# A change to a kernel

A Trainium2 kernel in raw Bass. Each change is traced through the code before it is run; then its result is given, and at the end why.

## The inputs

From the reference program:

~~~python
kernel_name = 'mk_prb_d1_jaxref_r4_0ad9c4'
_drawn_inputs = setup_inputs
def setup_inputs(seed: int=0):
    np.random.seed(seed)
    _w = jnp.asarray
    def _L0_attn_setup():
        import jax, jax.numpy as jnp
        import numpy as np
        NUM_HEADS = 16
        PHI = 1.6180339887
        STRIDE = 4
        LOCAL = 8
        def _strided_allowed(S):
            i = jnp.arange(S)[:, None]
            j = jnp.arange(S)[None, :]
            return (j % STRIDE == 0) | (jnp.abs(i - j) <= LOCAL)
        key = jax.random.key(seed)
        ks = jax.random.split(key, 6)
        B, S, H = (2, 512, 256)
        scale = H ** (-0.5)
        x = jax.random.normal(ks[0], (B, S, H), jnp.float32)
        q_w = jax.random.normal(ks[1], (H, H), jnp.float32) * scale
        k_w = jax.random.normal(ks[2], (H, H), jnp.float32) * scale
        v_w = jax.random.normal(ks[3], (H, H), jnp.float32) * scale
        o_w = jax.random.normal(ks[4], (H, H), jnp.float32) * scale
        o_b = jax.random.normal(ks[5], (H,), jnp.float32) * 0.01
        unity_scale = jnp.asarray(PHI, jnp.float32)
        return {'x': x, 'q_w': q_w, 'k_w': k_w, 'v_w': v_w, 'o_w': o_w, 'o_b': o_b, 'unity_scale': unity_scale}
    _L0_attn_in = _L0_attn_setup()
    def _L0_ffn_setup():
        import jax, jax.numpy as jnp
        import numpy as np
        FP8_MAX = 448.0
        key = jax.random.key(seed)
        k_x, k_w, k_b = jax.random.split(key, 3)
        B, S, IN, OUT = (4, 2048, 256, 256)
        x = jax.random.normal(k_x, (B, S, IN), dtype=jnp.float32)
        w_fp32 = jax.random.normal(k_w, (OUT, IN), dtype=jnp.float32)
        weight_fp8 = w_fp32.astype(jnp.float8_e4m3fn).astype(jnp.float32)
        bias = jax.random.normal(k_b, (OUT,), dtype=jnp.float32)
        input_scale = jnp.ones((1,), dtype=jnp.float32)
        weight_scale = jnp.ones((1,), dtype=jnp.float32)
        return {'x': x, 'weight_fp8': weight_fp8, 'bias': bias, 'input_scale': input_scale, 'weight_scale': weight_scale}
    _L0_ffn_in = _L0_ffn_setup()
    _d = {'L0_attn_x': _L0_attn_in['x'], 'L0_attn_q_w': _L0_attn_in['q_w'], 'L0_attn_k_w': _L0_attn_in['k_w'], 'L0_attn_v_w': _L0_attn_in['v_w'], 'L0_attn_o_w': _L0_attn_in['o_w'], 'L0_attn_o_b': _L0_attn_in['o_b'], 'L0_attn_unity_scale': _L0_attn_in['unity_scale'], 'L0_ffn_weight_fp8': _L0_ffn_in['weight_fp8'], 'L0_ffn_bias': _L0_ffn_in['bias'], 'L0_ffn_input_scale': _L0_ffn_in['input_scale'], 'L0_ffn_weight_scale': _L0_ffn_in['weight_scale']}
    _x0 = _d['L0_attn_x']
    _d['L0_attn_x'] = jax.random.normal(jax.random.fold_in(jax.random.key(seed), 1), (4, 2048, 256), dtype=_x0.dtype)
    del _x0
    return _d
def setup_inputs(seed=0):
    import zlib
    import numpy as np
    out = dict(_drawn_inputs(seed))
    spreads = {}
    factors = {'L0_attn_q_w': 8.0,
     'L0_attn_k_w': 8.0,
     'L0_attn_v_w': 8.0,
     'L0_attn_o_w': 8.0,
     'L0_attn_o_b': 200.0,
     'L0_ffn_bias': 3.561}
    for name, (base, spread) in spreads.items():
        noise = np.random.default_rng([zlib.crc32(name.encode()), seed]).standard_normal(out[name].shape)
        drawn = base * np.exp(spread * noise) if base else spread * noise
        out[name] = jnp.asarray(drawn.astype(out[name].dtype))
    for name, factor in factors.items():
        out[name] = (out[name] * factor).astype(out[name].dtype)
    return out
~~~

## The kernel

This version passes the check below. Parts that the changes do not touch are left out, as marked.

~~~python
from contextlib import ExitStack
import concourse.bass as bass
from concourse import mybir
F32 = mybir.dt.float32
BF16 = mybir.dt.bfloat16
F16 = mybir.dt.float16
I32 = mybir.dt.int32
ALU = mybir.AluOpType
ACT = mybir.ActivationFunctionType
AX_X = mybir.AxisListType.X
B, S, H = 4, 2048, 256
NH, D = 16, 16
P = 128
KC = H // P
CH = 512
TT = CH // P
CPB = S // CH
G, HG = 4, 4
NIT = B * G
STEPS = NIT * CPB
STRIDE, LOCAL = 4, 8
NS = S // STRIDE
WIN = (P + 2 * LOCAL) // STRIDE * (STRIDE - 1)
WSTEP = P // STRIDE * (STRIDE - 1)
WPAD = LOCAL // STRIDE * (STRIDE - 1)
PARTS = 3
KR = 6 * D
KM = P - PARTS
SK = WPAD + S + WPAD
QSLOTS = 4
K_PARTS = (0, 1, 2, 0, 1, 0)
Q_PARTS = (0, 0, 0, 1, 1, 2)
VW = 2 * D
EPS = 1e-5
BANDS = ((1, 18), (6, 6), (21, 5))
FP8_MAX = 448.0
FP8_MIN_NORMAL = 2.0 ** -6
ROUND = 1.5 * 2.0 ** 20
BIG = 2.0 ** 100
def chunks(eng, body):
    for n in range(-1, 3):
        body(0, n)
    with eng.Fori(0, B - 2) as j:
        for n in range(3, 3 + CPB):
            body(j, n)
    for n in range(B * CPB - CPB - 1, B * CPB):
        body(0, n)
# ... lines 48 to 58 left out
def part_project(nc, io, dram, keep, ctx):
    with ExitStack() as memory:
        def sb(name, shape, dt=F32):
            return memory.enter_context(nc.sbuf_tensor(name, shape, dt))
        def sem(name):
            return ctx.enter_context(nc.semaphore(name))
        ps = memory.enter_context(nc.psum_tensor("ps_project", [P, 8, CH], F32))
        ps_q, ps_t, ps_k, ps_v = (ps[:, 2 * i:2 * i + 2, :] for i in range(4))
        ps_f = ps_t
        wq, wk, wv = (sb(n, [P, KC, H]) for n in ("wq", "wk", "wv"))
        w8 = sb("w8", [P, KC, H])
        w8_parts = sb("w8_parts", [P, 2, KC, H], F16)
        bias = keep["bias"]
        bias_o = sb("bias_o", [P, H])
        scales = sb("scales", [P, 4])
        unity = sb("unity", [P, 3])
        stats = sb("stats", [P, TT, 6])
        mv = sb("mv", [P, TT, 2])
        var = sb("var", [P, TT])
        dev = sb("dev", [P, TT])
        newton = sb("newton", [P, 3, TT])
        rstd = sb("rstd", [P, TT])
        xn = sb("xn", [P, 2, TT, H])
        xnT = sb("xnT", [P, 2, KC, CH])
        qk_parts = sb("qk_parts", [P, 2, 2, PARTS, KC, CH], BF16)
        rest = sb("rest", [P, 2, KC, CH])
        v_sb = sb("v_sb", [P, 2, TT, NH, VW])
        quant = sb("quant", [P, KC, CH])
        power = sb("power", [P, KC, CH])
        y8 = sb("y8", [P, 2, KC, CH], F16)
        wq_loaded = sem("wq_loaded")
        wk_loaded = sem("wk_loaded")
        wv_loaded = sem("wv_loaded")
        biases_loaded = sem("biases_loaded")
        unity_loaded = sem("unity_loaded")
        tanh_ready = sem("tanh_ready")
        wq_ready = sem("wq_ready")
        scales_loaded = sem("scales_loaded")
        ident_loaded = sem("ident_loaded")
        w8_loaded = sem("w8_loaded")
        rest_loaded = sem("rest_loaded")
        masks_ready = sem("masks_ready")
        zeros_set = sem("zeros_set")
        pads_set = sem("pads_set")
        v_set = sem("v_set")
        pads_stored = sem("pads_stored")
        setup = sem("setup")
        w8_ready = sem("w8_ready")
        bias_ready = sem("bias_ready")
        x_loaded = [sem(f"x_loaded{i}") for i in range(2)]
        stat = sem("stat")
        var_ready = sem("var_ready")
        dev_ready = sem("dev_ready")
        xn_ready = sem("xn_ready")
        t_ready = sem("t_ready")
        xnT_ready = sem("xnT_ready")
        q_ready = sem("q_ready")
        k_ready = sem("k_ready")
        v_ready = sem("v_ready")
# ... lines 118 to 124 left out
        scaled_ready = sem("scaled_ready")
# ... lines 126 to 128 left out
        base_ready = sem("base_ready")
        qk_stored = [sem(f"qk_stored{i}") for i in range(2)]
        v_stored = [sem(f"v_stored{i}") for i in range(2)]
        x_rows = io["x"].rearrange("b (c t p) f -> (b c) p t f", t=TT, p=P)
        base = keep["base"].rearrange("p (c t) f -> p c (t f)", t=TT)
        x_in = keep["base"].rearrange("p (c t) f -> p c t f", t=TT)
        spare = keep["base"].rearrange("p t f -> p (t f)")[:, (B - 1) * S // P * H:]
        zeros = spare[0:NIT, -LOCAL * HG * VW // 2:]
        def half(j, n):
            return CPB // 2 * j + n // 2
        def in_order(keys):
            keys = keys.rearrange("p i (g r) -> p i g r", r=STRIDE)
            return keys[:, :, :, 0], keys[:, :, :, 1:]
        def by_stride(keys):
            ns = CH // STRIDE
            return keys[:, :, 0:ns], keys[:, :, ns:].rearrange("p i (g r) -> p i g r", r=STRIDE - 1)
        def sync_project(sp):
            sp.dma_start(x_in[:, 0], x_rows[0]).then_inc(x_loaded[0], 16)
            sp.dma_start(unity[:, 0:1], io["unity"].partition_broadcast(P)).then_inc(unity_loaded, 16)
            sp.dma_start(x_in[:, 1], x_rows[1]).then_inc(x_loaded[1], 16)
            sp.dma_start(scales[:, 0:1], io["input_scale"].partition_broadcast(P)).then_inc(scales_loaded, 16)
            sp.dma_start(scales[:, 1:2], io["weight_scale"].partition_broadcast(P)).then_inc(scales_loaded, 16)
            sp.dma_start(wv[:], io["v_w"].rearrange("(k p) f -> p k f", p=P)).then_inc(wv_loaded, 16)
            sp.dma_start(w8[:], io["w8T"].rearrange("(k p) f -> p k f", p=P)).then_inc(w8_loaded, 16)
            sp.wait_ge(stat, 1)
            sp.dma_start(x_in[:, 2], x_rows[2]).then_inc(x_loaded[0], 16)
            sp.dma_start(bias[:], io["ffn_bias"].partition_broadcast(P)).then_inc(biases_loaded, 16)
            sp.dma_start(bias_o[:], io["o_b"].partition_broadcast(P)).then_inc(biases_loaded, 16)
            sp.dma_start(keep["k_op"][KR:P], io["near_k"].bitcast(BF16)).then_inc(keep["bands_loaded"], 16)
            for slot in range(QSLOTS):
                sp.dma_start(keep["q_op"][KR:P, slot], io["near_q"].bitcast(BF16)[:, slot * CH:(slot + 1) * CH].unsqueeze(1)
                             .broadcast_to([P - KR, HG, CH])).then_inc(keep["bands_loaded"], 16)
            sp.dma_start(keep["wo"][:], io["o_w"].rearrange("(k p) f -> p k f", p=P)).then_inc(rest_loaded, 16)
            sp.wait_ge(zeros_set, 1)
# ... lines 163 to 197 left out
                if isinstance(c, int) and B * CPB - CPB <= c < B * CPB - CPB + 3:
                    first = c - (B * CPB - CPB)
                    load_q(sp, dram, keep["q_op"], keep["q_loaded"][first], 0, first, first)
            chunks(sp, body)
            sp.wait_ge(pads_stored, 16 * 4)
        def gpsimd_project(pool):
            nc.gpsimd.memset(zeros, 0.0).then_inc(zeros_set, 1)
            heads_k = keep["k_op"][0:KR].rearrange("r (h s) -> r h s", h=HG)
            nc.gpsimd.memset(heads_k[:, :, NS:NS + WPAD], 0.0).then_inc(pads_set, 1)
            nc.gpsimd.memset(heads_k[:, :, WPAD + S:], 0.0).then_inc(pads_set, 1)
            nc.gpsimd.memset(v_sb[:, 0, :, :, D:VW], 1.0).then_inc(v_set, 1)
            nc.gpsimd.memset(v_sb[:, 1, :, :, D:VW], 1.0).then_inc(v_set, 1)
            def body(j, n):
                c = CPB * j + n
                k = n % 2
                if isinstance(c, int) and c < 0:
                    return
                pool.wait_ge(power_ready, c + 1)
                if not (isinstance(c, int) and c < 1):
                    pool.wait_ge(f_ready, c)
                    pool.wait_ge(lo_ready, 2 * c)
                nc.gpsimd.tensor_tensor(quant[:], quant[:], power[:], ALU.add).then_inc(sum_ready, 1)
                pool.wait_ge(sum_ready, c + 1)
                pool.wait_ge(hi_ready, 2 * c + 1)
                nc.gpsimd.tensor_tensor(y8[:, k], quant[:], power[:], ALU.subtract).then_inc(y8_ready, 1)
                if isinstance(c, int) and c == 0:
                    pool.wait_ge(rest_loaded, 16)
                    nc.gpsimd.tensor_copy(keep["ident_bf"][:], keep["ident"][:]).then_inc(masks_ready, 1)
                    pool.wait_ge(masks_ready, 1)
                    pool.wait_ge(pads_stored, 16 * 4)
            chunks(pool, body)
        def scalar_project(act):
            def deviation(j, n, d):
                c = CPB * j + n + d
                if not (isinstance(c, int) and c > B * CPB - 1):
                    act.wait_ge(var_ready, c + 1)
                    nc.scalar.activation(dev[:], var[:], ACT.Sqrt).then_inc(dev_ready, 1)
            def body(j, n):
                c = CPB * j + n
                k = n % 2
                main = not (isinstance(c, int) and c < 0)
                ahead = not (isinstance(c, int) and c + 1 > B * CPB - 1)
                if main:
                    act.wait_ge(q_ready, c + 1)
                    if not (isinstance(c, int) and c < 2):
                        act.wait_ge(qk_stored[k], 16 * 9 * half(j, n))
                    nc.scalar.activation(qk_parts[:, k, 0, 0], ps_q, ACT.Copy).then_inc(hi_ready, 1)
                if ahead:
                    act.wait_ge(t_ready, c + 2)
                    if not (isinstance(c, int) and c < 1):
                        act.wait_ge(v_ready, c)
                        act.wait_ge(scaled_ready, c)
                    nc.scalar.activation(xnT[:, (n + 1) % 2], ps_t, ACT.Copy).then_inc(xnT_ready, 1)
                if main:
                    act.wait_ge(rest_ready, 2 * c + 1)
                    nc.scalar.activation(qk_parts[:, k, 0, 1], rest[:, 0], ACT.Copy).then_inc(mid_ready, 1)
                if not main:
                    deviation(j, n, 2)
                if ahead:
                    if not main:
                        act.wait_ge(bias_ready, 3)
                    else:
                        act.wait_ge(y8_ready, c + 1)
                    act.wait_ge(xnT_ready, c + 2)
                    nc.scalar.activation(quant[:], xnT[:, (n + 1) % 2], ACT.Copy,
                                         scale=scales[:, 2:3]).then_inc(scaled_ready, 1)
                if main:
                    deviation(j, n, 2)
                    act.wait_ge(k_ready, c + 1)
                    for to, src in zip(by_stride(qk_parts[:, k, 1, 0]), in_order(ps_k)):
                        last = nc.scalar.activation(to, src, ACT.Copy)
                    last.then_inc(hi_ready, 1)
                    act.wait_ge(rest_ready, 2 * c + 2)
                    nc.scalar.activation(qk_parts[:, k, 1, 1], rest[:, 1], ACT.Copy).then_inc(mid_ready, 1)
                    act.wait_ge(v_ready, c + 1)
                    if isinstance(c, int) and c == 0:
                        act.wait_ge(v_set, 2)
                    if not (isinstance(c, int) and c < 2):
                        act.wait_ge(v_stored[k], 16 * TT * half(j, n))
                    nc.scalar.activation(
                        v_sb[:, k].rearrange("p t h w -> p (t h) w")[:, :, 0:D],
                        ps_v.rearrange("p a (t w) -> p (a t) w", w=D), ACT.Copy).then_inc(v_copied, 1)
            act.dma_start(keep["ident"][:], io["ident"]).then_inc(ident_loaded, 16)
            act.dma_start(wq[:], io["q_w"].rearrange("(k p) f -> p k f", p=P)).then_inc(wq_loaded, 16)
            act.dma_start(wk[:], io["k_w"].rearrange("(k p) f -> p k f", p=P)).then_inc(wk_loaded, 16)
            act.wait_ge(unity_loaded, 16)
            nc.scalar.activation(unity[:, 1:2], unity[:, 0:1], ACT.Tanh, scale=0.5).then_inc(tanh_ready, 1)
            deviation(0, -1, 1)
            chunks(act, body)
        def vector_project(dve):
            def prepare_linear():
                dve.wait_ge(w8_loaded, 16)
                nc.vector.tensor_copy(w8_parts[:, 0], w8[:]).then_inc(setup, 1)
                dve.wait_ge(setup, 1)
                nc.vector.tensor_tensor(w8_parts[:, 1], w8[:], w8_parts[:, 0], ALU.subtract).then_inc(w8_ready, 1)
            def add_linear(c):
                dve.wait_ge(f_ready, c + 1)
                nc.vector.scalar_tensor_tensor(base[:, c], ps_f.rearrange("p a f -> p (a f)"), scales[:, 3:4],
                                               base[:, c], ALU.mult, ALU.add).then_inc(base_ready, 1)
            def row_stats(j, n):
                c, k = CPB * j + n, n % 2
                if isinstance(c, int) and c > B * CPB - 1:
                    return
                dve.wait_ge(x_loaded[k], 16 * (half(j, n) + 1))
                for t in range(TT):
                    last = nc.vector.bn_stats(stats[:, t], x_in[:, c, t])
                last.then_inc(stat, 1)
            def variance(j, n):
                c, k = CPB * j + n, n % 2
                if isinstance(c, int) and c > B * CPB - 1:
                    return
                done = 7 * c
                if isinstance(c, int):
                    dve.wait_ge(stat, done + 1)
                for t in range(TT):
                    last = nc.vector.bn_aggr(mv[:, t], stats[:, t])
                last.then_inc(stat, 1)
                dve.wait_ge(stat, done + 2)
                nc.vector.tensor_scalar(var[:], mv[:, :, 1], EPS, None, ALU.add).then_inc(var_ready, 1)
            def deviation(j, n):
                c, k = CPB * j + n, n % 2
                if isinstance(c, int) and c > B * CPB - 1:
                    return
                done = 7 * c
                dve.wait_ge(dev_ready, c + 1)
                nc.vector.reciprocal(newton[:, 0], dev[:]).then_inc(stat, 1)
                dve.wait_ge(stat, done + 3)
                nc.vector.tensor_tensor(newton[:, 1], newton[:, 0], newton[:, 0], ALU.mult).then_inc(stat, 1)
                dve.wait_ge(stat, done + 4)
                nc.vector.tensor_tensor(newton[:, 2], newton[:, 1], var[:], ALU.mult).then_inc(stat, 1)
                dve.wait_ge(stat, done + 5)
                nc.vector.tensor_scalar(newton[:, 1], newton[:, 2], -0.5, 1.5, ALU.mult, ALU.add).then_inc(stat, 1)
                dve.wait_ge(stat, done + 6)
                nc.vector.tensor_tensor(rstd[:], newton[:, 1], newton[:, 0], ALU.mult).then_inc(stat, 1)
            def normalise(j, n):
                c, k = CPB * j + n, n % 2
                if isinstance(c, int) and c > B * CPB - 1:
                    return
                done = 7 * c
                dve.wait_ge(stat, done + 7)
                if not (isinstance(c, int) and c < 2):
                    dve.wait_ge(t_ready, c - 1)
                for t in range(TT):
                    last = nc.vector.tensor_scalar(xn[:, k, t], x_in[:, c, t], mv[:, t, 0:1],
                                                   rstd[:, t:t + 1], ALU.subtract, ALU.mult)
                last.then_inc(xn_ready, 1)
            def cut(c, k, w):
                src = (ps_q, ps_k)[w]
                dve.wait_ge(hi_ready, 2 * c + w + 1)
                if not (isinstance(c, int) and c < 1):
                    dve.wait_ge(lo_ready, 2 * c + w - 1)
                if w == 0:
                    last = nc.vector.tensor_tensor(rest[:, w], src, qk_parts[:, k, w, 0], ALU.subtract)
                else:
                    for to, of, hi in zip(by_stride(rest[:, w]), in_order(src), by_stride(qk_parts[:, k, w, 0])):
                        last = nc.vector.tensor_tensor(to, of, hi, ALU.subtract)
                last.then_inc(rest_ready, 1)
            def fp8_power(j, n):
                c, k = CPB * j + n, n % 2
                if isinstance(c, int) and c > B * CPB - 1:
                    return
                dve.wait_ge(scaled_ready, c + 1)
                nc.vector.tensor_scalar(quant[:], quant[:], FP8_MAX, -FP8_MAX, ALU.min,
                                        ALU.max).then_inc(quant_chain, 1)
                dve.wait_ge(quant_chain, 2 * c + 1)
                nc.vector.tensor_scalar(power[:].bitcast(I32), quant[:].bitcast(I32), 0x7F800000, None,
                                        ALU.bitwise_and).then_inc(quant_chain, 1)
                dve.wait_ge(quant_chain, 2 * c + 2)
                nc.vector.tensor_scalar(power[:], power[:], FP8_MIN_NORMAL, ROUND, ALU.max,
                                        ALU.mult).then_inc(power_ready, 1)
            def low_part(c, k, w):
                dve.wait_ge(mid_ready, 2 * c + w + 1)
                nc.vector.tensor_tensor(qk_parts[:, k, w, 2], rest[:, w], qk_parts[:, k, w, 1],
                                        ALU.subtract).then_inc(lo_ready, 1)
            def body(j, n):
                c, k = CPB * j + n, n % 2
                main = not (isinstance(c, int) and c < 0)
                if not main:
                    return first()
                if main and not (isinstance(c, int) and c < 1):
                    add_linear(c - 1)
                row_stats(j, n + 2)
                if not isinstance(c, int):
                    dve.wait_ge(stat, 7 * (c + 2) + 1)
                if main:
                    cut(c, k, 0)
                variance(j, n + 2)
                if main:
                    low_part(c, k, 0)
                fp8_power(j, n + 1)
                deviation(j, n + 2)
                if main:
                    cut(c, k, 1)
                normalise(j, n + 2)
                if main:
                    low_part(c, k, 1)
            def first():
                row_stats(0, 1)
                variance(0, 1)
                deviation(0, 1)
                normalise(0, 1)
                prepare_linear()
                fp8_power(0, 0)
            row_stats(0, 0)
            variance(0, 0)
            deviation(0, 0)
            normalise(0, 0)
            dve.wait_ge(scales_loaded, 16 * 2)
            nc.vector.reciprocal(scales[:, 2:3], scales[:, 0:1]).then_inc(bias_ready, 1)
            nc.vector.tensor_tensor(scales[:, 3:4], scales[:, 0:1], scales[:, 1:2], ALU.mult).then_inc(bias_ready, 1)
            dve.wait_ge(tanh_ready, 1)
            nc.vector.tensor_scalar(unity[:, 2:3], unity[:, 1:2], 0.5 * D ** -0.5, 0.5 * D ** -0.5, ALU.mult,
                                    ALU.add).then_inc(bias_ready, 1)
            dve.wait_ge(bias_ready, 3)
            dve.wait_ge(wq_loaded, 16)
            nc.vector.tensor_scalar(wq[:], wq[:], unity[:, 2:3], None, ALU.mult).then_inc(wq_ready, 1)
            chunks(dve, body)
            dve.wait_ge(biases_loaded, 16 * 2)
            nc.vector.tensor_tensor(bias[:], bias[:], bias_o[:], ALU.add).then_inc(bias_ready, 1)
            add_linear(B * CPB - 1)
        def tensor_project(pe):
            pe.wait_ge(ident_loaded, 16)
            def body(j, n):
                c = CPB * j + n
                k, k1 = n % 2, (n + 1) % 2
                main = not (isinstance(c, int) and c < 0)
                ahead = not (isinstance(c, int) and c + 1 > B * CPB - 1)
                if main:
                    if isinstance(c, int) and c == 0:
                        pe.wait_ge(wq_ready, 1)
                    pe.wait_ge(xnT_ready, c + 1)
                    if not (isinstance(c, int) and c < 1):
                        pe.wait_ge(rest_ready, 2 * c - 1)
                    for m in range(KC):
                        for i in range(KC):
                            last = nc.tensor.matmul(ps_q[:, m], wq[:, i, m * P:(m + 1) * P], xnT[:, k, i],
                                                    start=(i == 0), stop=(i == KC - 1))
                    last.then_inc(q_ready, 1)
                if ahead:
                    pe.wait_ge(xn_ready, c + 2)
                    if not (isinstance(c, int) and c < 1):
                        pe.wait_ge(base_ready, c)
                    for i in range(KC):
                        for t in range(TT):
                            last = nc.tensor.transpose(ps_t[:, i, t * P:(t + 1) * P],
                                                       xn[:, k1, t, i * P:(i + 1) * P], keep["ident"][:])
                    last.then_inc(t_ready, 1)
                if main:
                    if not (isinstance(c, int) and c < 1):
                        pe.wait_ge(rest_ready, 2 * c)
                    if isinstance(c, int) and c == 0:
                        pe.wait_ge(wk_loaded, 16)
                    for m in range(KC):
                        for i in range(KC):
                            last = nc.tensor.matmul(ps_k[:, m], wk[:, i, m * P:(m + 1) * P], xnT[:, k, i],
                                                    start=(i == 0), stop=(i == KC - 1))
                    last.then_inc(k_ready, 1)
                    if not (isinstance(c, int) and c < 1):
                        pe.wait_ge(v_copied, c)
                    if isinstance(c, int) and c == 0:
                        pe.wait_ge(wv_loaded, 16)
                    for t in range(TT):
                        for i in range(KC):
                            last = nc.tensor.matmul(ps_v[:, t // 2, t % 2 * H:(t % 2 + 1) * H],
                                                    xnT[:, k, i, t * P:(t + 1) * P], wv[:, i],
                                                    start=(i == 0), stop=(i == KC - 1))
                    last.then_inc(v_ready, 1)
                    if isinstance(c, int) and c == 0:
                        pe.wait_ge(w8_ready, 1)
                    pe.wait_ge(y8_ready, c + 1)
                    if ahead:
                        pe.wait_ge(xnT_ready, c + 2)
                    else:
                        pe.wait_ge(base_ready, c)
                    for t in range(TT):
                        for i in range(KC):
                            for part in range(2):
                                last = nc.tensor.matmul(ps_f[:, t // 2, t % 2 * H:(t % 2 + 1) * H],
                                                        y8[:, k, i, t * P:(t + 1) * P], w8_parts[:, part, i],
                                                        start=(i == 0 and part == 0),
                                                        stop=(i == KC - 1 and part == 1))
                    last.then_inc(f_ready, 1)
            chunks(pe, body)
        done = dict(f_ready=f_ready, lo_ready=lo_ready, mid_ready=mid_ready, rest_ready=rest_ready, v_copied=v_copied,
# ... lines 482 to 484 left out
ROUNDS = NS // P + 1
ENTRIES = ROUNDS * HG + 1
S_BANKS, U_BANKS = 4, 3
OUTS = 3
AHEAD = 10
TURN = 17
FIRST, LAST = -2, STEPS + 2
SCORES = (
# ... lines 493 to 498 left out
COPY_AFTER, MOVE_AFTER = ("far", 1, 1), ("far", 1, 2)
LOAD_AFTER = SCORES[SCORES.index(("negmax",)) + 1]
MAXIMA = (
# ... lines 502 to 509 left out
def part_attend(nc, io, dram, keep, out, ctx, done):
    class Step:
        def __init__(self, j, n):
            self.j, self.n = j, n
        def at(self, d=0):
            return 2 * CPB * self.j + self.n + d
        def exists(self, d=0):
            return not isinstance(self.at(d), int) or 0 <= self.at(d) < STEPS
        def queries(self, d=0):
            return (self.n + d) % CPB
        def slot(self, d=0):
            return (self.n + d) % QSLOTS
        def iteration(self, d=0):
            return 2 * self.j + (self.n + d) // CPB
        def parity(self, d=0):
            return (self.n + d) // CPB % 2
        def half_iteration(self, d=0):
            return self.j + (self.n + d) // CPB // 2
        def entries(self):
            return entries(self.n)
# ... lines 530 to 542 left out
    def sb(name, shape, dt=F32):
        return ctx.enter_context(nc.sbuf_tensor(name, shape, dt))
    def sem(name):
        return ctx.enter_context(nc.semaphore(name))
    ps = ctx.enter_context(nc.psum_tensor("ps_attend", [P, 8, CH], F32))
    ps_s = [ps[:, i] for i in (2, 3, 6, 5)]
    ps_u = [ps[:, i] for i in (0, 1, 4)]
    ps_o = ps[:, 7]
    q_op = keep["q_op"]
    k_op = [keep["k_op"], sb("k_op1", [P, HG * SK], BF16)]
    v_op = [sb(f"v_op{i}", [P, NS // P + S // P, HG * VW]) for i in range(2)]
    probs = sb("probs", [P, ROUNDS, HG, CH])
    out_rows = sb("out_rows", [P, OUTS, CH])
    peak_far = sb("peak_far", [P, HG, TT])
    peak_near = sb("peak_near", [P, HG, TT])
    peak = sb("peak", [P, 2, HG, TT])
    peak_rest = sb("peak_rest", [P, HG, TT])
    negmax = sb("negmax", [P, 2, PARTS, HG, TT], BF16)
    negmax_rows = sb("negmax_rows", [PARTS * HG * TT, 2, P], BF16)
    sums = sb("sums", [HG * CH // P, P])
    shares = sb("shares", [HG * CH // P, P])
    share_rows = sb("share_rows", [P, CH])
    pads_set = done["pads_set"]
    q_loaded = keep["q_loaded"]
    k_loaded = keep["k_loaded"]
    v_loaded = [sem(f"v_loaded{i}") for i in range(2)]
    s_ready = sem("s_ready")
    s_used = sem("s_used")
# ... lines 571 to 592 left out
    base = keep["base"].rearrange("p (c t) f -> p c (t f)", t=TT)
# ... lines 594 to 597 left out
    def window(h, tile):
        return h * SK + NS + WSTEP * tile
    def gpsimd_attend(pool):
        pool.wait_ge(done["base_ready"], B * CPB)
        heads_k = k_op[1][0:KR].rearrange("r (h s) -> r h s", h=HG)
        nc.gpsimd.memset(heads_k[:, :, NS:NS + WPAD], 0.0).then_inc(pads_set, 1)
        nc.gpsimd.memset(heads_k[:, :, WPAD + S:], 0.0).then_inc(pads_set, 1)
        nc.gpsimd.memset(share_rows[:], 1.0).then_inc(pads_set, 1)
        def add_bias(c):
            rows = base[:, c].rearrange("p (t f) -> p t f", t=TT)
            nc.gpsimd.tensor_tensor(rows, rows, keep["bias"][:].unsqueeze(1).broadcast_to([P, TT, H]),
                                    ALU.add).then_inc(bias_added, 1)
        def body(st):
            if st.exists(-3):
                rows = out_rows[:, (st.n - 3) % OUTS]
                pool.wait_ge(negmax_ready, min(st.at(1), STEPS))
                pool.wait_ge(shares_loaded, 16 * HG * st.at(-2))
                nc.gpsimd.tensor_tensor(rows, rows, share_rows[:], ALU.mult).then_inc(attn_ready, 1)
            if st.exists(1):
                if st.exists(-3):
                    pool.wait_ge(attn_ready, st.at(-2))
                pool.wait_ge(peak_ready, st.at(2))
                done, parts, top = 3 * st.at(1), negmax[:, (st.n + 1) % 2], peak[:, (st.n + 1) % 2]
                nc.gpsimd.tensor_copy(parts[:, 0], top).then_inc(peak_chain, 1)
                pool.wait_ge(peak_chain, done + 1)
                nc.gpsimd.tensor_tensor(peak_rest[:], top, parts[:, 0], ALU.subtract).then_inc(peak_chain, 1)
                pool.wait_ge(peak_chain, done + 2)
                nc.gpsimd.tensor_copy(parts[:, 1], peak_rest[:]).then_inc(peak_chain, 1)
                pool.wait_ge(peak_chain, done + 3)
                nc.gpsimd.tensor_tensor(parts[:, 2], peak_rest[:], parts[:, 1],
                                        ALU.subtract).then_inc(negmax_ready, 1)
            if st.exists() and st.n % G == 1:
                add_bias(st.n // G)
# ... lines 631 to 726 left out
        def body(st):
            todo = st.entries()
            for kind in todo:
                act.wait_ge(s_ready, st.entry(kind))
                if kind[0] == "negmax":
                    if st.n >= 1:
                        act.wait_ge(negmax_loaded, 16 * st.at())
                    ins = nc.scalar.activation(negmax_rows[:, st.n % 2],
                                               ps_s[st.bank(kind)][0:PARTS * HG * TT, 0:P], ACT.Copy)
                elif kind[0] == "far":
                    r, h = kind[1:]
                    if h == 0 and st.n >= 1:
                        act.wait_ge(pv_done, ROUNDS * st.at(-1) + r + 1)
                    ins = nc.scalar.activation(probs[:, r, h], ps_s[st.bank(kind)], ACT.Exp)
                else:
                    h = kind[1]
                    if h == 0 and st.n >= 1:
                        act.wait_ge(pv_done, ROUNDS * st.at())
                    ins = nc.scalar.activation(probs[0:WIN, ROUNDS - 1, h], ps_s[st.bank(kind)][0:WIN], ACT.Exp)
                ins.then_inc(s_used, 1)
                if kind == COPY_AFTER and st.n >= 1:
                    copy_out(st)
                if kind == MOVE_AFTER and st.n >= 1:
                    move_sums(st)
                if ("negmax",) in todo:
                    if kind == LOAD_AFTER or st.n == -1:
                        move_negmax(st)
            if st.n == STEPS:
                copy_out(st)
                move_sums(st)
# ... lines 757 to 777 left out
        def body(st):
            def turn_sums():
                dve.wait_ge(sums_loaded, 16 * st.at())
                if st.exists(-2):
                    dve.wait_ge(shares_stored, 16 * st.at(-1))
                nc.vector.reciprocal(shares[:], sums[:]).then_inc(shares_ready, 1)
            def maximum():
                dve.wait_ge(u_used, st.units() + AHEAD)
                if st.exists(-1):
                    dve.wait_ge(negmax_ready, st.at())
                nc.vector.tensor_tensor(peak[:, (st.n + 1) % 2], peak_far[:], peak_near[:], ALU.max).then_inc(peak_ready, 1)
            for i, kind in enumerate(MAXIMA):
                if i == AHEAD and st.exists(1):
                    maximum()
                if not st.exists(1 if i < AHEAD else 2):
                    continue
                if i == AHEAD and st.exists(1):
                    dve.wait_ge(peak_ready, st.at(2))
                if i == TURN and st.exists(-1):
                    turn_sums()
                n = st.units() + i
                dve.wait_ge(u_ready, n + 1)
                bank = ps_u[n % U_BANKS]
                if kind[0] == "far":
                    tile, h = kind[1:]
                    ins = nc.vector.tensor_reduce(peak_far[:, h, tile:tile + 1], bank, AX_X, ALU.max)
                else:
                    tile = kind[1]
                    ins = nc.vector.tensor_reduce(peak_near[:, :, tile],
                                                  bank[:, 0:HG * WIN].rearrange("p (h w) -> p h w", h=HG),
                                                  AX_X, ALU.max)
                ins.then_inc(u_used, 1)
            if st.exists(-1) and not st.exists(2):
                turn_sums()
# ... lines 812 to 827 left out
    def tensor_attend(pe):
# ... lines 829 to 966 left out
        def project(j, n):
# ... lines 968 to 975 left out
            for t in range(TT):
                for i in range(KC):
                    last = nc.tensor.matmul(ps_y[n][:, t // 2, t % 2 * H:(t % 2 + 1) * H],
                                            heads[:, n, i, t * P:(t + 1) * P], keep["wo"][:, i],
                                            start=(i == 0), stop=(i == KC - 1))
            last.then_inc(y_ready, 1)
        pe.wait_ge(keep["bands_loaded"], 16 * (QSLOTS + 1))
        pe.wait_ge(pads_set, 2)
# ... lines 984 to 995 left out
        for t in range(TT):
            pe.wait_ge(total_ready, (B - 1) * CPB + (t >= 2))
            for i in range(KC):
                last = nc.tensor.matmul(last_y[t][:, 0:H], heads[:, CPB - 1, i, t * P:(t + 1) * P],
                                        keep["wo"][:, i], start=(i == 0), stop=(i == KC - 1))
            last.then_inc(y_ready, 1)
    return sync_attend, gpsimd_attend, scalar_attend, vector_attend, tensor_attend
def build(nc, io, out):
    dram = {
        "qk": [nc.dram_tensor(f"{n}_parts_dram", [PARTS, NIT, HG * D, S], BF16).ap() for n in "qk"],
        "v": nc.dram_tensor("v_dram", [NIT, LOCAL + S + LOCAL, HG * VW], F32).ap(),
        "attn": nc.dram_tensor("attn_dram", [NIT, HG * D, S], F32).ap(),
        "shares": nc.dram_tensor("shares_dram", [HG, CH], F32).ap(),
    }
    with ExitStack() as ctx:
        def sb(name, shape, dt=F32):
            return ctx.enter_context(nc.sbuf_tensor(name, shape, dt))
        keep = {
            "ident": sb("ident", [P, P]),
            "ident_bf": sb("ident_bf", [P, P], BF16),
            "base": sb("base", [P, B * S // P, H]),
            "bias": sb("bias", [P, H]),
            "q_op": sb("q_op", [P, QSLOTS, HG, CH], BF16),
            "k_op": sb("k_op0", [P, HG * SK], BF16),
            "q_loaded": [ctx.enter_context(nc.semaphore(f"q_loaded{i}")) for i in range(QSLOTS)],
            "k_loaded": [ctx.enter_context(nc.semaphore(f"k_loaded{i}")) for i in range(2)],
            "bands_loaded": ctx.enter_context(nc.semaphore("bands_loaded")),
            "wo": sb("wo", [P, KC, H]),
        }
        done, project = part_project(nc, io, dram, keep, ctx)
        attend = part_attend(nc, io, dram, keep, out, ctx, done)
        block = ctx.enter_context(nc.Block())
        @block.sync
        def _(sp):
            project[0](sp)
            attend[0](sp)
# ... lines 1032 to 1047 left out
def kernel(L0_attn_x, L0_attn_q_w, L0_attn_k_w, L0_attn_v_w, L0_attn_o_w, L0_attn_o_b, L0_attn_unity_scale,
# ... lines 1049 to 1061 left out
    def bf16_bits(a):
        return np.ascontiguousarray(a.astype(np.float32).view(np.uint32) >> 16).astype(np.uint16)
# ... lines 1064 to 1083 left out
    io = {n: nc.dram_tensor(f"in_{n}", a.shape, mybir.dt.from_np(a.dtype), kind="ExternalInput").ap()
          for n, a in arrays.items()}
    out = nc.dram_tensor("out", [B, S, H], F32, kind="ExternalOutput").ap()
# ... lines 1087 to 1090 left out
~~~

## The check

Each version is built for the chip and then run in the instruction-level simulator with its race detector on. The run must end, and the outputs must be finite and agree with the reference within bounds. A version can fail by a data race, a semaphore race, a deadlock, NaN or inf, wrong values, a read of memory that it has not written, or a refusal by the build. The simulator fills memory that was never written with NaN and refuses most reads of bytes that still belong to an earlier tile.

## Change 1, to the kernel above

~~~diff
--- before.py
+++ after.py
@@ -4,6 +4,7 @@
 F32 = mybir.dt.float32
 BF16 = mybir.dt.bfloat16
 F16 = mybir.dt.float16
+F32R = mybir.dt.float32r
 I32 = mybir.dt.int32
 ALU = mybir.AluOpType
 ACT = mybir.ActivationFunctionType
@@ -65,8 +66,9 @@
         ps = memory.enter_context(nc.psum_tensor("ps_project", [P, 8, CH], F32))
         ps_q, ps_t, ps_k, ps_v = (ps[:, 2 * i:2 * i + 2, :] for i in range(4))
         ps_f = ps_t
-        wq, wk, wv = (sb(n, [P, KC, H]) for n in ("wq", "wk", "wv"))
-        w8 = sb("w8", [P, KC, H])
+        spare = keep["base"].rearrange("p t f -> p (t f)")[:, (B - 1) * S // P * H:]
+        wq, wk, wv, w8 = (spare[:, i * KC * H:(i + 1) * KC * H].rearrange("p (k f) -> p k f", k=KC) for i in range(4))
+        wq_parts, wk_parts, wv_parts = (sb(f"{n}_parts", [P, 2, KC, H], F32R) for n in ("wq", "wk", "wv"))
         w8_parts = sb("w8_parts", [P, 2, KC, H], F16)
         bias = keep["bias"]
         bias_o = sb("bias_o", [P, H])
@@ -74,12 +76,12 @@
         unity = sb("unity", [P, 3])
         stats = sb("stats", [P, TT, 6])
         mv = sb("mv", [P, TT, 2])
-        var = sb("var", [P, TT])
+        eps = sb("eps", [P, 1])
         dev = sb("dev", [P, TT])
         newton = sb("newton", [P, 3, TT])
         rstd = sb("rstd", [P, TT])
         xn = sb("xn", [P, 2, TT, H])
-        xnT = sb("xnT", [P, 2, KC, CH])
+        xnT = sb("xnT", [P, 2, 2, KC, CH], F32R)
         qk_parts = sb("qk_parts", [P, 2, 2, PARTS, KC, CH], BF16)
         rest = sb("rest", [P, 2, KC, CH])
         v_sb = sb("v_sb", [P, 2, TT, NH, VW])
@@ -93,6 +95,10 @@
         unity_loaded = sem("unity_loaded")
         tanh_ready = sem("tanh_ready")
         wq_ready = sem("wq_ready")
+        wk_high = sem("wk_high")
+        wk_ready = sem("wk_ready")
+        wv_high = sem("wv_high")
+        wv_ready = sem("wv_ready")
         scales_loaded = sem("scales_loaded")
         ident_loaded = sem("ident_loaded")
         w8_loaded = sem("w8_loaded")
@@ -107,7 +113,8 @@
         bias_ready = sem("bias_ready")
         x_loaded = [sem(f"x_loaded{i}") for i in range(2)]
         stat = sem("stat")
-        var_ready = sem("var_ready")
+        eps_set = sem("eps_set")
+        low_ready = sem("low_ready")
         dev_ready = sem("dev_ready")
         xn_ready = sem("xn_ready")
         t_ready = sem("t_ready")
@@ -132,7 +139,6 @@
         x_rows = io["x"].rearrange("b (c t p) f -> (b c) p t f", t=TT, p=P)
         base = keep["base"].rearrange("p (c t) f -> p c (t f)", t=TT)
         x_in = keep["base"].rearrange("p (c t) f -> p c t f", t=TT)
-        spare = keep["base"].rearrange("p t f -> p (t f)")[:, (B - 1) * S // P * H:]
         zeros = spare[0:NIT, -LOCAL * HG * VW // 2:]
         def half(j, n):
             return CPB // 2 * j + n // 2
@@ -201,6 +207,7 @@
             chunks(sp, body)
             sp.wait_ge(pads_stored, 16 * 4)
         def gpsimd_project(pool):
+            nc.gpsimd.memset(eps[:], EPS).then_inc(eps_set, 1)
             nc.gpsimd.memset(zeros, 0.0).then_inc(zeros_set, 1)
             heads_k = keep["k_op"][0:KR].rearrange("r (h s) -> r h s", h=HG)
             nc.gpsimd.memset(heads_k[:, :, NS:NS + WPAD], 0.0).then_inc(pads_set, 1)
@@ -230,8 +237,8 @@
             def deviation(j, n, d):
                 c = CPB * j + n + d
                 if not (isinstance(c, int) and c > B * CPB - 1):
-                    act.wait_ge(var_ready, c + 1)
-                    nc.scalar.activation(dev[:], var[:], ACT.Sqrt).then_inc(dev_ready, 1)
+                    act.wait_ge(stat, 7 * c + 2)
+                    nc.scalar.activation(dev[:], mv[:, :, 1], ACT.Sqrt, bias=eps[:]).then_inc(dev_ready, 1)
             def body(j, n):
                 c = CPB * j + n
                 k = n % 2
@@ -246,8 +253,7 @@
                     act.wait_ge(t_ready, c + 2)
                     if not (isinstance(c, int) and c < 1):
                         act.wait_ge(v_ready, c)
-                        act.wait_ge(scaled_ready, c)
-                    nc.scalar.activation(xnT[:, (n + 1) % 2], ps_t, ACT.Copy).then_inc(xnT_ready, 1)
+                    nc.scalar.activation(xnT[:, (n + 1) % 2, 0], ps_t, ACT.Copy).then_inc(xnT_ready, 1)
                 if main:
                     act.wait_ge(rest_ready, 2 * c + 1)
                     nc.scalar.activation(qk_parts[:, k, 0, 1], rest[:, 0], ACT.Copy).then_inc(mid_ready, 1)
@@ -258,9 +264,8 @@
                         act.wait_ge(bias_ready, 3)
                     else:
                         act.wait_ge(y8_ready, c + 1)
-                    act.wait_ge(xnT_ready, c + 2)
-                    nc.scalar.activation(quant[:], xnT[:, (n + 1) % 2], ACT.Copy,
-                                         scale=scales[:, 2:3]).then_inc(scaled_ready, 1)
+                    act.wait_ge(low_ready, c + 2)
+                    nc.scalar.activation(quant[:], ps_t, ACT.Copy, scale=scales[:, 2:3]).then_inc(scaled_ready, 1)
                 if main:
                     deviation(j, n, 2)
                     act.wait_ge(k_ready, c + 1)
@@ -280,9 +285,14 @@
             act.dma_start(keep["ident"][:], io["ident"]).then_inc(ident_loaded, 16)
             act.dma_start(wq[:], io["q_w"].rearrange("(k p) f -> p k f", p=P)).then_inc(wq_loaded, 16)
             act.dma_start(wk[:], io["k_w"].rearrange("(k p) f -> p k f", p=P)).then_inc(wk_loaded, 16)
+            act.wait_ge(eps_set, 1)
             act.wait_ge(unity_loaded, 16)
             nc.scalar.activation(unity[:, 1:2], unity[:, 0:1], ACT.Tanh, scale=0.5).then_inc(tanh_ready, 1)
             deviation(0, -1, 1)
+            act.wait_ge(wk_loaded, 16)
+            nc.scalar.activation(wk_parts[:, 0], wk[:], ACT.Copy).then_inc(wk_high, 1)
+            act.wait_ge(wv_loaded, 16)
+            nc.scalar.activation(wv_parts[:, 0], wv[:], ACT.Copy).then_inc(wv_high, 1)
             chunks(act, body)
         def vector_project(dve):
             def prepare_linear():
@@ -312,8 +322,6 @@
                 for t in range(TT):
                     last = nc.vector.bn_aggr(mv[:, t], stats[:, t])
                 last.then_inc(stat, 1)
-                dve.wait_ge(stat, done + 2)
-                nc.vector.tensor_scalar(var[:], mv[:, :, 1], EPS, None, ALU.add).then_inc(var_ready, 1)
             def deviation(j, n):
                 c, k = CPB * j + n, n % 2
                 if isinstance(c, int) and c > B * CPB - 1:
@@ -324,7 +332,8 @@
                 dve.wait_ge(stat, done + 3)
                 nc.vector.tensor_tensor(newton[:, 1], newton[:, 0], newton[:, 0], ALU.mult).then_inc(stat, 1)
                 dve.wait_ge(stat, done + 4)
-                nc.vector.tensor_tensor(newton[:, 2], newton[:, 1], var[:], ALU.mult).then_inc(stat, 1)
+                nc.vector.scalar_tensor_tensor(newton[:, 2], mv[:, :, 1], EPS, newton[:, 1], ALU.add,
+                                               ALU.mult).then_inc(stat, 1)
                 dve.wait_ge(stat, done + 5)
                 nc.vector.tensor_scalar(newton[:, 1], newton[:, 2], -0.5, 1.5, ALU.mult, ALU.add).then_inc(stat, 1)
                 dve.wait_ge(stat, done + 6)
@@ -352,6 +361,15 @@
                     for to, of, hi in zip(by_stride(rest[:, w]), in_order(src), by_stride(qk_parts[:, k, w, 0])):
                         last = nc.vector.tensor_tensor(to, of, hi, ALU.subtract)
                 last.then_inc(rest_ready, 1)
+            def low_rows(j, n):
+                c, k = CPB * j + n, n % 2
+                if isinstance(c, int) and c > B * CPB - 1:
+                    return
+                dve.wait_ge(xnT_ready, c + 1)
+                if not (isinstance(c, int) and c < 2):
+                    dve.wait_ge(v_ready, c - 1)
+                nc.vector.tensor_tensor(xnT[:, k, 1], ps_t, xnT[:, k, 0].bitcast(F32),
+                                        ALU.subtract).then_inc(low_ready, 1)
             def fp8_power(j, n):
                 c, k = CPB * j + n, n % 2
                 if isinstance(c, int) and c > B * CPB - 1:
@@ -382,6 +400,7 @@
                 if main:
                     cut(c, k, 0)
                 variance(j, n + 2)
+                low_rows(j, n + 1)
                 if main:
                     low_part(c, k, 0)
                 fp8_power(j, n + 1)
@@ -396,6 +415,13 @@
                 variance(0, 1)
                 deviation(0, 1)
                 normalise(0, 1)
+                dve.wait_ge(wk_high, 1)
+                nc.vector.tensor_tensor(wk_parts[:, 1], wk[:], wk_parts[:, 0].bitcast(F32),
+                                        ALU.subtract).then_inc(wk_ready, 1)
+                dve.wait_ge(wv_high, 1)
+                nc.vector.tensor_tensor(wv_parts[:, 1], wv[:], wv_parts[:, 0].bitcast(F32),
+                                        ALU.subtract).then_inc(wv_ready, 1)
+                low_rows(0, 0)
                 prepare_linear()
                 fp8_power(0, 0)
             row_stats(0, 0)
@@ -411,6 +437,11 @@
             dve.wait_ge(bias_ready, 3)
             dve.wait_ge(wq_loaded, 16)
             nc.vector.tensor_scalar(wq[:], wq[:], unity[:, 2:3], None, ALU.mult).then_inc(wq_ready, 1)
+            dve.wait_ge(wq_ready, 1)
+            nc.vector.tensor_copy(wq_parts[:, 0], wq[:]).then_inc(wq_ready, 1)
+            dve.wait_ge(wq_ready, 2)
+            nc.vector.tensor_tensor(wq_parts[:, 1], wq[:], wq_parts[:, 0].bitcast(F32),
+                                    ALU.subtract).then_inc(wq_ready, 1)
             chunks(dve, body)
             dve.wait_ge(biases_loaded, 16 * 2)
             nc.vector.tensor_tensor(bias[:], bias[:], bias_o[:], ALU.add).then_inc(bias_ready, 1)
@@ -424,17 +455,25 @@
                 ahead = not (isinstance(c, int) and c + 1 > B * CPB - 1)
                 if main:
                     if isinstance(c, int) and c == 0:
-                        pe.wait_ge(wq_ready, 1)
+                        pe.wait_ge(wq_ready, 3)
                     pe.wait_ge(xnT_ready, c + 1)
                     if not (isinstance(c, int) and c < 1):
                         pe.wait_ge(rest_ready, 2 * c - 1)
                     for m in range(KC):
+                        for w, x in ((0, 0), (1, 0)):
+                            for i in range(KC):
+                                nc.tensor.matmul(ps_q[:, m], wq_parts[:, w, i, m * P:(m + 1) * P], xnT[:, k, x, i],
+                                                 start=(w == i == 0), stop=False)
+                    pe.wait_ge(low_ready, c + 1)
+                    for m in range(KC):
                         for i in range(KC):
-                            last = nc.tensor.matmul(ps_q[:, m], wq[:, i, m * P:(m + 1) * P], xnT[:, k, i],
-                                                    start=(i == 0), stop=(i == KC - 1))
+                            last = nc.tensor.matmul(ps_q[:, m], wq_parts[:, 0, i, m * P:(m + 1) * P], xnT[:, k, 1, i],
+                                                    start=False, stop=(i == KC - 1))
                     last.then_inc(q_ready, 1)
                 if ahead:
                     pe.wait_ge(xn_ready, c + 2)
+                    if isinstance(c, int) and c == 0:
+                        pe.wait_ge(scaled_ready, 1)
                     if not (isinstance(c, int) and c < 1):
                         pe.wait_ge(base_ready, c)
                     for i in range(KC):
@@ -446,27 +485,30 @@
                     if not (isinstance(c, int) and c < 1):
                         pe.wait_ge(rest_ready, 2 * c)
                     if isinstance(c, int) and c == 0:
-                        pe.wait_ge(wk_loaded, 16)
+                        pe.wait_ge(wk_ready, 1)
                     for m in range(KC):
-                        for i in range(KC):
-                            last = nc.tensor.matmul(ps_k[:, m], wk[:, i, m * P:(m + 1) * P], xnT[:, k, i],
-                                                    start=(i == 0), stop=(i == KC - 1))
+                        for w, x in ((0, 0), (1, 0), (0, 1)):
+                            for i in range(KC):
+                                last = nc.tensor.matmul(ps_k[:, m], wk_parts[:, w, i, m * P:(m + 1) * P],
+                                                        xnT[:, k, x, i], start=(w == x == i == 0),
+                                                        stop=(x == 1 and i == KC - 1))
                     last.then_inc(k_ready, 1)
                     if not (isinstance(c, int) and c < 1):
                         pe.wait_ge(v_copied, c)
                     if isinstance(c, int) and c == 0:
-                        pe.wait_ge(wv_loaded, 16)
+                        pe.wait_ge(wv_ready, 1)
                     for t in range(TT):
-                        for i in range(KC):
-                            last = nc.tensor.matmul(ps_v[:, t // 2, t % 2 * H:(t % 2 + 1) * H],
-                                                    xnT[:, k, i, t * P:(t + 1) * P], wv[:, i],
-                                                    start=(i == 0), stop=(i == KC - 1))
+                        for w, x in ((0, 0), (1, 0), (0, 1)):
+                            for i in range(KC):
+                                last = nc.tensor.matmul(ps_v[:, t // 2, t % 2 * H:(t % 2 + 1) * H],
+                                                        xnT[:, k, x, i, t * P:(t + 1) * P], wv_parts[:, w, i],
+                                                        start=(w == x == i == 0), stop=(x == 1 and i == KC - 1))
                     last.then_inc(v_ready, 1)
                     if isinstance(c, int) and c == 0:
                         pe.wait_ge(w8_ready, 1)
                     pe.wait_ge(y8_ready, c + 1)
                     if ahead:
-                        pe.wait_ge(xnT_ready, c + 2)
+                        pe.wait_ge(scaled_ready, c + 2)
                     else:
                         pe.wait_ge(base_ready, c)
                     for t in range(TT):
@@ -553,15 +595,11 @@
     v_op = [sb(f"v_op{i}", [P, NS // P + S // P, HG * VW]) for i in range(2)]
     probs = sb("probs", [P, ROUNDS, HG, CH])
     out_rows = sb("out_rows", [P, OUTS, CH])
-    peak_far = sb("peak_far", [P, HG, TT])
-    peak_near = sb("peak_near", [P, HG, TT])
-    peak = sb("peak", [P, 2, HG, TT])
-    peak_rest = sb("peak_rest", [P, HG, TT])
-    negmax = sb("negmax", [P, 2, PARTS, HG, TT], BF16)
-    negmax_rows = sb("negmax_rows", [PARTS * HG * TT, 2, P], BF16)
+    peak_far, peak_near, peak, peak_rest = (keep[n] for n in ("peak_far", "peak_near", "peak", "peak_rest"))
+    negmax, negmax_rows = keep["negmax"], keep["negmax_rows"]
     sums = sb("sums", [HG * CH // P, P])
     shares = sb("shares", [HG * CH // P, P])
-    share_rows = sb("share_rows", [P, CH])
+    share_rows = keep["share_rows"]
     pads_set = done["pads_set"]
     q_loaded = keep["q_loaded"]
     k_loaded = keep["k_loaded"]
@@ -1021,6 +1059,13 @@
             "k_loaded": [ctx.enter_context(nc.semaphore(f"k_loaded{i}")) for i in range(2)],
             "bands_loaded": ctx.enter_context(nc.semaphore("bands_loaded")),
             "wo": sb("wo", [P, KC, H]),
+            "share_rows": sb("share_rows", [P, CH]),
+            "negmax": sb("negmax", [P, 2, PARTS, HG, TT], BF16),
+            "negmax_rows": sb("negmax_rows", [PARTS * HG * TT, 2, P], BF16),
+            "peak_far": sb("peak_far", [P, HG, TT]),
+            "peak_near": sb("peak_near", [P, HG, TT]),
+            "peak": sb("peak", [P, 2, HG, TT]),
+            "peak_rest": sb("peak_rest", [P, HG, TT]),
         }
         done, project = part_project(nc, io, dram, keep, ctx)
         attend = part_attend(nc, io, dram, keep, out, ctx, done)
~~~

### Trace

1. The diff, hunk by hunk.
   - `F32R` is defined.
   - `wq, wk, wv, w8` become views of `keep["base"]`, with new F32R `wq_parts`, `wk_parts`, `wv_parts`.
   - `var` goes and `eps` comes. `xnT` gets a high/low axis and F32R.
   - Semaphores `wk_high`, `wk_ready`, `wv_high`, `wv_ready`, `eps_set`, `low_ready` are added and `var_ready` goes. `spare` moves up.
   - GPSIMD sets `eps`. ScalarE takes Sqrt from `mv` with a bias, and `quant` from `ps_t`, and makes the high parts of wk and wv.
   - VectorE gains `low_rows` and the low weight parts, and a fused Newton step.
   - TensorE runs three-product matmuls with waits `low_ready`, `scaled_ready`, `wk_ready`, `wv_ready`.
   - `share_rows`, `negmax`, `negmax_rows` and the peak buffers move from the attend part to `keep`.

2. Do the weight views meet another use of `base`? `spare` starts at column 3·16·256 = 12288 and has 4096 floats. Each view takes 512, so the four take spare[0:2048], which is `x_in[:, 12]` and `x_in[:, 13]`. `zeros` is spare[3584:4096], inside chunk 15, and is disjoint. The x loads of chunks 12 and 13 are issued in the left-out `sync_project` body. The last weight reads are in VectorE's setup and `first()`: wq_parts, wk, wv (after `wk_high`, `wv_high`, so the ScalarE reads precede) and `prepare_linear`. All precede VectorE's statistics of chunk 2. A load of chunk 12 on `x_loaded[0]` must come after chunk 10's full count was consumed, or `16 * (half(j, n) + 1)` would be ambiguous; the shown chunk-2 load follows `stat` 1 in this style. The exact pacing line is unseen, but nothing printed contradicts it.

3. Weight parts. VectorE scales `wq` (`wq_ready` 1), waits, copies the high part (2), waits, and subtracts (3); TensorE waits for 3. `wk_parts[:, 0]` is written by ScalarE after `wk_loaded`; VectorE waits `wk_high`, writes `[:, 1]`, and TensorE waits `wk_ready`. The wv path is alike. Every F32R operand is written under dtype F32R, and subtractions read it as F32. Closed, with both matmul operands of one dtype.

4. Does the `stat` arithmetic survive without `var`? Per chunk: bn_stats 1, bn_aggr 2, reciprocal 3, square 4, product 5, affine 6, rstd 7. That is still seven, as `done = 7 * c` needs. ScalarE waits `7 * c + 2`, and only VectorE increments `stat`. For c = 0 the wait is 2, for c = 1 it is 9. ScalarE reads `mv`; the next bn_aggr into `mv` follows `dve.wait_ge(dev_ready, c + 1)` of the same chunk, so the read is finished. `eps` is covered by `act.wait_ge(eps_set, 1)`. The product is (var + EPS)·y², the same formula.

5. Can `ps_t` (banks 2 and 3) be touched by two engines at once? The Trainium skill's PSUM page says two engines in one bank and quadrant collide, reads included. Chain for chunk c+1: transposes, `t_ready` c+2, ScalarE copy, `xnT_ready` c+2, VectorE `low_rows`, `low_ready` c+2, ScalarE `quant`, `scaled_ready` c+2, TensorE `f(c)`, `f_ready` c+1, VectorE `add_linear(c)`, `base_ready` c+1, then the next transposes. Every link has its wait. The odd trip is c = 0, where no `base_ready` wait exists; `pe.wait_ge(scaled_ready, 1)` holds chunk 1's transposes behind chunk 0's `quant`. On c = 15, `f` waits `base_ready` 15, the last reader of that bank. No overlap arises.

6. `xnT` reuse. ScalarE's write for chunk c+1 replaces chunk c−1 in that slot after `v_ready` c. VectorE's earlier read of the high half in `low_rows(c−1)` gave `low_ready` c, which TensorE took before finishing q of c−1, hence before v. `low_rows` for its own c waits `v_ready` c−1 once c ≥ 2, thus chunk c−2 is read out. TensorE reads the low half only after `low_ready` c+1, and k and v follow in its queue. The dropped `scaled_ready` wait guarded `quant`'s read of `xnT`, which no longer exists.

7. Is there a cycle at start? VectorE finishes chunk 0's normalise (`xn_ready` 1). TensorE transposes; ScalarE, having loaded wk and wv and made the high parts, copies and then does Sqrt for chunk 1 at `stat` 9. VectorE in `first()` reached 9 before waiting `dev_ready` 2. It then takes the weights, `low_rows(0, 0)` gives `low_ready` 1, ScalarE (with `bias_ready` 3) gives `scaled_ready` 1, and `fp8_power` proceeds. The SP loads of wv and w8 precede its `stat` wait. No cycle.

8. A middle trip, c = 5. TensorE q(5) needs `low_ready` 6 from VectorE's body 4. VectorE body 5: `add_linear(4)`, cut, variance(7), `low_rows(6)` needs `xnT_ready` 7, which needs transposes waiting `base_ready` 5 and `xn_ready` 7, both already given. ScalarE's mid copy needs `rest_ready` 11, issued before `low_rows`. Its `quant` needs `y8_ready` 6; GPSIMD needs `power_ready` 6, `f_ready` 5, `lo_ready` 10, `hi_ready` 11, all earlier. `f(5)` then needs `scaled_ready` 7. It progresses.

9. Matmul groups. The first q loop leaves `ps_q[:, 0]` and `ps_q[:, 1]` open, but they are different 2 KiB banks. k finishes one bank at a time; v completes a half-bank group before the next start. Flags `w == x == i == 0` occur once per group. Dropping only low·low should cost little accuracy.

10. Space and aliasing. Keep: 512 + 256 + 65536 + 1024 + 16384 + 16480 + 2048 + 3072 (the moved set) = 105312. Project: 12288 + 2048 + 1024 + 240 small + 8192 + 16384 + 24576 + 8192 + 16384 + 4096·3 = 101616. The sum is 206928 bytes against about 208 KiB, which fits even with small padding. The attend buffers reuse project memory and now shift: `out_rows`, `sums` and `shares` land over `v_sb`, where an unfinished v store might still read. Earlier `probs` covered `v_sb` wholly, so ScalarE's `probs` writes needed the stores finished; `copy_out` comes only from step 1, after those. The guard lines are left out. `share_rows` and the peak buffers, which GPSIMD and VectorE write early, have fresh bytes in `keep`. `k_op[1]` memsets follow `base_ready` 16, after all reads of the weight parts, `eps` and `xn`.

11. Weighing: no printed line fails. The riskiest new access is `low_rows` and `quant` reading `ps_t` late, closed by `pe.wait_ge(scaled_ready, c + 2)` and, for chunk 0, `pe.wait_ge(scaled_ready, 1)`. The remaining doubt is a race through the shifted aliasing behind unseen guards. The forecast is a pass.

Verdict before the run: it passes the check (chance of passing: 80 in 100).

### Result

The version passed the check. It also gave the right result on a Trainium2 chip.

## Why change 1 passed

A near version failed with a data race:

~~~text
PsumBankConflict: PSUM bank conflict (core 0): PE WRITE(ps_project) and the earlier Activation READ(ps_project) both use PSUM bank 2, partitions 0-31, and nothing orders them: the earlier instruction is Activation instruction #10 and engine PE is only synchronized with Activation instructions through #9.
Prior Instruction I-3155 : ACT Activation wait:S[low_ready]>=1 out=[dt.float32@quant_set:[[1024, 128], [1, 1024]]] in=[dt.float32@ps_project_set+1024:[[4096, 128], [1, 1024]], 0, dt.float32@scales_set+2:[[4, 128], [1, 1]], 0] func=ActivationFunctionType.Copy  update:S[scaled_ready]++1
[cut]
~~~

From that version to this one (the hunks that bear on the fault; 4 others are left out):

~~~diff
--- before.py
+++ after.py
@@ -474,4 +473,6 @@
                 if ahead:
                     pe.wait_ge(xn_ready, c + 2)
+                    if isinstance(c, int) and c == 0:
+                        pe.wait_ge(scaled_ready, 1)
                     if not (isinstance(c, int) and c < 1):
                         pe.wait_ge(base_ready, c)
~~~

The riskiest spot is `ps_t`, PSUM banks 2 and 3. Before the change ScalarE read it once per chunk, and TensorE's `pe.wait_ge(xnT_ready, c + 1)` ordered chunk 1's transposes after that read. Now `low_rows` and then the `quant` activation read it too. `pe.wait_ge(low_ready, c + 1)` covers VectorE's read, not ScalarE's.

From c = 1 on, `pe.wait_ge(base_ready, c)` covers it: `add_linear(c - 1)` follows `f(c - 1)`, which waited for `scaled_ready` c + 1. At c = 0 that wait is skipped, and `pe.wait_ge(scaled_ready, 1)` takes its place.

The near version lacks exactly that line. Its message names the Activation that waits for `low_ready` >= 1, reads `ps_project` at element 1024 (bank 2), writes `quant` and increments `scaled_ready`: chunk 0's quant. The part of the message shown prints only the prior instruction; the PE write is likely a transpose of chunk 1, since the added wait stands directly before those transposes. The rule, that two engines may not meet unordered in one bank and quadrant, is in the message and in the Trainium skill's PSUM page. The four other hunks between the two versions are not printed here; they are marked as not bearing on the fault.

The trace in hindsight. The forecast was right. Step 5 decided it: it followed every `ps_t` access, singled out c = 0 as the trip without `base_ready`, and named the `scaled_ready` wait that the near version lacks. Recounted: the `stat` values, the semaphore values at c = 5, the `spare` offsets, and the sums 105312, 101616 and 206928 all agree with the printed code. No conclusion of a step is proved false. One phrase of step 7 is off: SP, not ScalarE, issues the load of wv, and ScalarE only waits for it with `act.wait_ge(wv_loaded, 16)`.

Step 2's pacing of the chunk 12 and 13 loads, and step 10's guards on `v_sb` bytes now under `out_rows`, `sums` and `shares`, rested on left-out lines. The pass settles both doubts for the checker. The chip run gave the right result too, but does not by itself prove the order of those accesses.

To carry over. When a change adds a later reader of a PSUM bank, check that the next TensorE write to it waits for that reader, and test the first trip separately where a guard such as `c < 1` skips the usual wait.
